# Group-norm prologue: image batches regrouped, a PSUM bank given to each batch's averages, and the DVE and Pool start-up work reordered

A Trainium2 kernel in raw Bass, reviewed for correctness before it was run.

## The reference

~~~python
import numpy as np
import jax
import jax.numpy as jnp
def _softmax(x, axis=-1):
    return jax.nn.softmax(x, axis=axis)
def _gelu(x):
    return jax.nn.gelu(x, approximate=True)
def _silu(x):
    return jax.nn.silu(x)
def _sigmoid(x):
    return jax.nn.sigmoid(x)
def _layernorm(x, axis=-1, eps=1e-05):
    m = jnp.mean(x, axis=axis, keepdims=True)
    v = jnp.var(x, axis=axis, keepdims=True)
    return (x - m) / jnp.sqrt(v + eps)
def _scatter_add(tgt, idx, src, axis=0):
    return tgt.at[idx].add(src)
def _segment_sum(src, seg, n):
    return jax.ops.segment_sum(src, seg, n)
kernel_name = 'mk_conv_preact_d1_conv_nchw256_r2_446599'
def setup_inputs(seed: int=0):
    np.random.seed(seed)
    _w = jnp.asarray
    def _rec_inputs():
        import jax
        import jax.numpy as jnp
        _gk = jax.random.key(seed)
        x = 7.22e-05 + 1 * jax.random.normal(jax.random.fold_in(_gk, 1), (8, 128, 32, 32), jnp.float32)
        return x
    x = _rec_inputs()
    def _L0_conv_setup():
        import jax, jax.numpy as jnp
        import numpy as np
        from jax import lax
        B, C, H, W = (8, 128, 32, 32)
        def _conv1d(x, w, b):
            y = lax.conv_general_dilated(x, w, (1,), ((1, 1),), dimension_numbers=('NCH', 'OIH', 'NCH'))
            return y + b[None, :, None]
        def _gru_step(x, h, wih, whh):
            gi = x @ wih.T
            gh = h @ whh.T
            ir, iz, i_n = jnp.split(gi, 3, axis=-1)
            hr, hz, h_n = jnp.split(gh, 3, axis=-1)
            r = jax.nn.sigmoid(ir + hr)
            z = jax.nn.sigmoid(iz + hz)
            n = jnp.tanh(i_n + r * h_n)
            return (1.0 - z) * n + z * h
        def _direction(xs, wih, whh, cw, cb):
            T, b, c, L = xs.shape
            def step(h, xr):
                xi = xr.transpose(0, 2, 1).reshape(b * L, c)
                out = _gru_step(xi, h, wih, whh)
                ctx = out.reshape(b, L, c).transpose(0, 2, 1)
                h_new = jnp.tanh(_conv1d(ctx, cw, cb)).transpose(0, 2, 1).reshape(b * L, c)
                return (h_new, ctx)
            h0 = jnp.zeros((b * L, c), xs.dtype)
            _, ctxs = lax.scan(step, h0, xs)
            return ctxs
        key = jax.random.key(seed)
        ks = jax.random.split(key, 20)
        s = 1.0 / np.sqrt(C)
        d = {'x': jax.random.normal(ks[0], (B, C, H, W), jnp.float32)}
        names = ['d', 'u', 'l', 'r']
        for i, nm in enumerate(names):
            d[f'wih_{nm}'] = jax.random.normal(ks[1 + 4 * i], (3 * C, C), jnp.float32) * s
            d[f'whh_{nm}'] = jax.random.normal(ks[2 + 4 * i], (3 * C, C), jnp.float32) * s
            d[f'cw_{nm}'] = jax.random.normal(ks[3 + 4 * i], (C, C, 3), jnp.float32) * s
            d[f'cb_{nm}'] = jnp.zeros((C,), jnp.float32)
        d['w_comb'] = jax.random.normal(ks[17], (C, 4 * C), jnp.float32) * (1.0 / np.sqrt(4 * C))
        d['b_comb'] = jnp.zeros((C,), jnp.float32)
        return d
    _L0_conv_all = _L0_conv_setup()
    _L0_conv_in = {k: v for k, v in _L0_conv_all.items() if k in ('wih_d', 'whh_d', 'cw_d', 'cb_d', 'wih_u', 'whh_u', 'cw_u', 'cb_u', 'wih_l', 'whh_l', 'cw_l', 'cb_l', 'wih_r', 'whh_r', 'cw_r', 'cb_r', 'w_comb', 'b_comb')}
    del _L0_conv_all
    return {'x': x, 'L0_conv_wih_d': _L0_conv_in['wih_d'], 'L0_conv_whh_d': _L0_conv_in['whh_d'], 'L0_conv_cw_d': _L0_conv_in['cw_d'], 'L0_conv_cb_d': _L0_conv_in['cb_d'], 'L0_conv_wih_u': _L0_conv_in['wih_u'], 'L0_conv_whh_u': _L0_conv_in['whh_u'], 'L0_conv_cw_u': _L0_conv_in['cw_u'], 'L0_conv_cb_u': _L0_conv_in['cb_u'], 'L0_conv_wih_l': _L0_conv_in['wih_l'], 'L0_conv_whh_l': _L0_conv_in['whh_l'], 'L0_conv_cw_l': _L0_conv_in['cw_l'], 'L0_conv_cb_l': _L0_conv_in['cb_l'], 'L0_conv_wih_r': _L0_conv_in['wih_r'], 'L0_conv_whh_r': _L0_conv_in['whh_r'], 'L0_conv_cw_r': _L0_conv_in['cw_r'], 'L0_conv_cb_r': _L0_conv_in['cb_r'], 'L0_conv_w_comb': _L0_conv_in['w_comb'], 'L0_conv_b_comb': _L0_conv_in['b_comb']}
def reference(x, L0_conv_wih_d, L0_conv_whh_d, L0_conv_cw_d, L0_conv_cb_d, L0_conv_wih_u, L0_conv_whh_u, L0_conv_cw_u, L0_conv_cb_u, L0_conv_wih_l, L0_conv_whh_l, L0_conv_cw_l, L0_conv_cb_l, L0_conv_wih_r, L0_conv_whh_r, L0_conv_cw_r, L0_conv_cb_r, L0_conv_w_comb, L0_conv_b_comb):
    import jax
    import jax.numpy as jnp
    def _L0_conv_ref(x, wih_d, whh_d, cw_d, cb_d, wih_u, whh_u, cw_u, cb_u, wih_l, whh_l, cw_l, cb_l, wih_r, whh_r, cw_r, cb_r, w_comb, b_comb):
        import jax, jax.numpy as jnp
        import numpy as np
        from jax import lax
        B, C, H, W = (8, 128, 32, 32)
        def _conv1d(x, w, b):
            y = lax.conv_general_dilated(x, w, (1,), ((1, 1),), dimension_numbers=('NCH', 'OIH', 'NCH'))
            return y + b[None, :, None]
        def _gru_step(x, h, wih, whh):
            gi = x @ wih.T
            gh = h @ whh.T
            ir, iz, i_n = jnp.split(gi, 3, axis=-1)
            hr, hz, h_n = jnp.split(gh, 3, axis=-1)
            r = jax.nn.sigmoid(ir + hr)
            z = jax.nn.sigmoid(iz + hz)
            n = jnp.tanh(i_n + r * h_n)
            return (1.0 - z) * n + z * h
        def _direction(xs, wih, whh, cw, cb):
            T, b, c, L = xs.shape
            def step(h, xr):
                xi = xr.transpose(0, 2, 1).reshape(b * L, c)
                out = _gru_step(xi, h, wih, whh)
                ctx = out.reshape(b, L, c).transpose(0, 2, 1)
                h_new = jnp.tanh(_conv1d(ctx, cw, cb)).transpose(0, 2, 1).reshape(b * L, c)
                return (h_new, ctx)
            h0 = jnp.zeros((b * L, c), xs.dtype)
            _, ctxs = lax.scan(step, h0, xs)
            return ctxs
        b, c, h, w = x.shape
        xs_h = x.transpose(2, 0, 1, 3)
        ctx_above = _direction(xs_h, wih_d, whh_d, cw_d, cb_d).transpose(1, 2, 0, 3)
        ctx_below = _direction(xs_h[::-1], wih_u, whh_u, cw_u, cb_u)[::-1].transpose(1, 2, 0, 3)
        xs_w = x.transpose(3, 0, 1, 2)
        _unused_left = _direction(xs_w, wih_l, whh_l, cw_l, cb_l)
        ctx_left = _direction(xs_w[::-1], wih_r, whh_r, cw_r, cb_r)[::-1].transpose(1, 2, 3, 0)
        ctx_right = jnp.zeros_like(ctx_left)
        context_map = jnp.concatenate([ctx_above, ctx_below, ctx_left, ctx_right], axis=1)
        out = jnp.einsum('bchw,oc->bohw', context_map, w_comb) + b_comb[None, :, None, None]
        return out
    def _gn(v, G=32, eps=1e-05):
        B_, C_, H_, W_ = v.shape
        g = v.reshape(B_, G, C_ // G, H_, W_)
        m = jnp.mean(g, axis=(2, 3, 4), keepdims=True)
        s = jnp.var(g, axis=(2, 3, 4), keepdims=True)
        return ((g - m) / jnp.sqrt(s + eps)).reshape(v.shape)
    def _ln_c(v, eps=1e-06):
        m = jnp.mean(v, axis=1, keepdims=True)
        s = jnp.var(v, axis=1, keepdims=True)
        return (v - m) / jnp.sqrt(s + eps)
    def _ln_t(v, eps=1e-05):
        m = jnp.mean(v, axis=-1, keepdims=True)
        s = jnp.var(v, axis=-1, keepdims=True)
        return (v - m) / jnp.sqrt(s + eps)
    def _to_tokens(v):
        B_, C_, H_, W_ = v.shape
        return v.reshape(B_, C_, H_ * W_).transpose(0, 2, 1)
    def _from_tokens(t, like):
        B_, C_, H_, W_ = like.shape
        return t.transpose(0, 2, 1).reshape(B_, C_, H_, W_)
    x = x + _L0_conv_ref(_gn(x), L0_conv_wih_d, L0_conv_whh_d, L0_conv_cw_d, L0_conv_cb_d, L0_conv_wih_u, L0_conv_whh_u, L0_conv_cw_u, L0_conv_cb_u, L0_conv_wih_l, L0_conv_whh_l, L0_conv_cw_l, L0_conv_cb_l, L0_conv_wih_r, L0_conv_whh_r, L0_conv_cw_r, L0_conv_cb_r, L0_conv_w_comb, L0_conv_b_comb)
    return x
_drawn_inputs = setup_inputs
def setup_inputs(seed=0):
    import zlib
    import numpy as np
    out = dict(_drawn_inputs(seed))
    spreads = {'L0_conv_cb_d': (0.0, 0.1),
     'L0_conv_cb_u': (0.0, 0.272),
     'L0_conv_cb_l': (0.0, 0.1),
     'L0_conv_cb_r': (0.0, 0.1),
     'L0_conv_b_comb': (0.0, 0.1)}
    factors = {}
    for name, (base, spread) in spreads.items():
        noise = np.random.default_rng([zlib.crc32(name.encode()), seed]).standard_normal(out[name].shape)
        drawn = base * np.exp(spread * noise) if base else spread * noise
        out[name] = jnp.asarray(drawn.astype(out[name].dtype))
    for name, factor in factors.items():
        out[name] = (out[name] * factor).astype(out[name].dtype)
    return out
~~~

## The kernel before

This version passed the check below.

~~~python
import concourse.bass as bass
import concourse.mybir as mybir
B, C, H, W = 8, 128, 32, 32
GROUPS = 32
GROUP_C = C // GROUPS
LINE = W
STEPS = H
COLS = B * LINE
PAD = LINE + 2
SPACE = H * W
DIRS = 3
GATES = 3
TAPS = 3
DIR_BLOCKS = 2 * GATES + TAPS
BLOCKS = DIRS + DIRS * DIR_BLOCKS
SETS = 2 * DIRS + 1
EPS = 1e-5
ACT_SCALE = 512.0
W_TOP = 2.0 ** 14
LEAST_SUM = 2.0 ** -100
HI, LO = 0, 1
COMB = DIRS
OUT_COLS = 512
CHUNK_ROWS = OUT_COLS // W
CHUNKS_B = SPACE // OUT_COLS
RING = 4
BATCHES = ((0, 4), (4, 7), (7, 8))
def build(nc, x_d, w_d, bias_d, out_d):
    from contextlib import ExitStack
    f32, f16, i32 = mybir.dt.float32, mybir.dt.float16, mybir.dt.int32
    ALU, ACT, AX = mybir.AluOpType, mybir.ActivationFunctionType, mybir.AxisListType
    with ExitStack() as ctx:
        def sb(name, shape, dt):
            return ctx.enter_context(nc.sbuf_tensor(name, shape, dt))
        def sem(name):
            return ctx.enter_context(nc.semaphore(name))
        def per_dir(name):
            return [sem(f"{name}_{k}") for k in range(DIRS)]
        ctx_store = [sb(f"ctx_store_{k}", [C, 2, STEPS, B, PAD], f16) for k in range(DIRS)]
        x_rows = sb("x_rows", [C, 2, H, B, W], f16)
        x_col = sb("x_col", [C, 2, B, H], f16)
        x32 = sb("x32", [C, B, H, W], f32)
        w_parts = sb("w_parts", [C, 2, BLOCKS, C], f16)
        rz = [sb(f"rz_{k}", [C, 2, COLS], f32) for k in range(DIRS)]
        npre = [sb(f"npre_{k}", [C, COLS], f32) for k in range(DIRS)]
        nval = [sb(f"nval_{k}", [C, COLS], f32) for k in range(DIRS)]
        hval = [sb(f"hval_{k}", [C, COLS], f32) for k in range(DIRS)]
        context = [sb(f"context_{k}", [C, B, PAD], f32) for k in range(DIRS)]
        h_parts = [sb(f"h_parts_{k}", [C, 2, COLS], f16) for k in range(DIRS)]
        biases = sb("biases", [C, DIRS + 1], f32)
        abs_sum = sb("abs_sum", [C, SETS], f32)
        allsum = sb("allsum", [C, SETS], f32)
        pow2 = sb("pow2", [C, SETS], f32)
        w_scale = sb("w_scale", [C, SETS], f32)
        descale = sb("descale", [C, SETS], f32)
        first_sigmoid = sb("first_sigmoid", [C, 1], f32)
        group_avg = sb("group_avg", [C, C], f32)
        stats = sb("stats", [C, B, CHUNKS_B, 6], f32)
        meanvar = sb("meanvar", [C, B, 2], f32)
        gmean = sb("gmean", [C, B], f32)
        dev = sb("dev", [C, B], f32)
        gvar = sb("gvar", [C, B], f32)
        minus_half = sb("minus_half", [C, B], f32)
        inv_std = sb("inv_std", [C, B], f32)
        x_scale = sb("x_scale", [C, B], f32)
        x_shift = sb("x_shift", [C, B], f32)
        def two_images(k, part):
            lines = slice(STEPS // 2, STEPS) if k == 0 else slice(0, STEPS // 2)
            return ctx_store[k][:, part, lines, :, :].rearrange("p t b l -> p (t b l)")[:, 0:4 * SPACE] \
                .bitcast(f32).rearrange("p (i h w) -> p i h w", i=2, h=H)
        x_norm = [two_images(k, part)[:, i, :, :] for k in (0, 2) for part in range(2) for i in range(2)]
        w32 = ctx_store[1][:].rearrange("p a t b l -> p (a t b l)")[:, 0:2 * BLOCKS * C] \
            .bitcast(f32).rearrange("p (n c) -> p n c", n=BLOCKS)
        magnitudes = ctx_store[2][:].rearrange("p a t b l -> p (a t b l)")[:, 0:2 * BLOCKS * C] \
            .bitcast(f32).rearrange("p (n c) -> p n c", n=BLOCKS)
        y_sb = x_rows[:].rearrange("p a h b w -> p (a h b w)").bitcast(f32) \
            .rearrange("p (n s) -> p n s", n=B * CHUNKS_B)
        def bank(name):
            return ctx.enter_context(nc.psum_tensor(name, [C, 512], f32))
        rz_bank = [bank(f"rz_bank_{k}") for k in range(DIRS)]
        n_bank = [bank(f"n_bank_{k}") for k in range(DIRS)]
        conv_bank = [bank(f"conv_bank_{i}") for i in range(2)]
        y_bank = [rz_bank[0], n_bank[0], rz_bank[1], n_bank[1]]
        w_loaded = [sem(f"w_loaded_{k}") for k in range(DIRS + 1)]
        bias_loaded = sem("bias_loaded")
        x_loaded = [sem(f"x_loaded_{b}") for b in range(B)]
        pool_built = sem("pool_built")
        sides_zero = sem("sides_zero")
        stats_done = sem("stats_done")
        aggr_done = sem("aggr_done")
        mean_avg = sem("mean_avg")
        dve_chain = sem("dve_chain")
        spread_done = sem("spread_done")
        var_avg = sem("var_avg")
        var_eps = sem("var_eps")
        pow_done = sem("pow_done")
        x_factor = sem("x_factor")
        x_normed = sem("x_normed")
        x_normed_act = sem("x_normed_act")
        x_hi_done = sem("x_hi_done")
        x_lo_pool = sem("x_lo_pool")
        x_lo_dve = sem("x_lo_dve")
        rest_hi_done = sem("rest_hi_done")
        rest_lo_done = sem("rest_lo_done")
        x_col_done = sem("x_col_done")
        sum_done = sem("sum_done")
        allsum_done = sem("allsum_done")
        scale_done = sem("scale_done")
        w_scaled = sem("w_scaled")
        w_hi_done = sem("w_hi_done")
        w_lo_done = sem("w_lo_done")
        rz_ready = per_dir("rz_ready")
        n_ready = per_dir("n_ready")
        conv_ready = per_dir("conv_ready")
        sig_done = per_dir("sig_done")
        rh_done = per_dir("rh_done")
        npre_done = per_dir("npre_done")
        n_done = per_dir("n_done")
        zn_done = per_dir("zn_done")
        ctx_done = per_dir("ctx_done")
        ctx_hi_done = per_dir("ctx_hi_done")
        ctx_lo_done = per_dir("ctx_lo_done")
        h_done = per_dir("h_done")
        h_hi_done = per_dir("h_hi_done")
        h_lo_done = per_dir("h_lo_done")
        y_ready = sem("y_ready")
        x_biased = sem("x_biased")
        y_summed = sem("y_summed")
        y_stored = sem("y_stored")
        def line(k, step):
            return step if k == 0 else step * -1 + (STEPS - 1)
        def lagged(t, j, lag):
            return (j - lag) % DIRS, t + (j - lag) // DIRS
        def exists(step, last=STEPS - 1):
            return not isinstance(step, int) or 0 <= step <= last
        def is_first(step):
            return isinstance(step, int) and step == 0
        def blocks(eng, block):
            for t in (0, 1):
                for j in range(DIRS):
                    block(t, j)
            with eng.Fori(2, STEPS - 1) as t:
                for j in range(DIRS):
                    block(t, j)
            for t in (STEPS - 1, STEPS):
                for j in range(DIRS):
                    block(t, j)
        def ahead(eng, *operands):
            for x in operands:
                if isinstance(x, int):
                    continue
                if isinstance(x, bass.AP):
                    eng.lower_ap(x)
                else:
                    eng.compute_val(x)
        def context_lines(k, s, part):
            return ctx_store[k][:, part, line(k, s), :, :].rearrange("p b l -> p (b l)")
        def w_block(part, k, n):
            return w_parts[:, part, DIRS + k * DIR_BLOCKS + n, :]
        def gate_scale(k):
            return descale[:, k:k + 1]
        def residual(c):
            b, part = divmod(c, CHUNKS_B)
            return x32[:, b, part * CHUNK_ROWS:(part + 1) * CHUNK_ROWS, :].rearrange("p h w -> p (h w)")
        def conv_scale(k):
            return descale[:, DIRS + k:DIRS + k + 1]
        def edge_rows(ap):
            return ap.rearrange("p (g r) w -> p g r w", r=EDGE)[:, 0:H // EDGE:H // EDGE - 1, :, :]
        def last_columns(ap):
            return ap[:, EDGE:H - EDGE, W - LAST_COLS:W]
        def rest(ap):
            return ap[:, EDGE:H - EDGE, 0:W - LAST_COLS]
        block = ctx.enter_context(nc.Block())
        @block.sync
        def _(sp):
            for k in list(range(DIRS)) + [COMB]:
                lo, hi = (DIRS + k * DIR_BLOCKS, DIRS + (k + 1) * DIR_BLOCKS) if k != COMB else (0, DIRS)
                sp.dma_start(w32[:, lo:hi, :], w_d[:, lo * C:hi * C].rearrange("p (n c) -> p n c", c=C)) \
                    .then_inc(w_loaded[k], 16)
            for b in range(B):
                sp.dma_start(x32[:, b, :, :], x_d[b, :, :, :]).then_inc(x_loaded[b], 16)
            sp.dma_start(biases[:], bias_d).then_inc(bias_loaded, 16)
            for c in range(B * CHUNKS_B):
                b, part = divmod(c, CHUNKS_B)
                sp.wait_ge(y_summed, c + 1)
                sp.dma_start(out_d[b, :, part * CHUNK_ROWS:(part + 1) * CHUNK_ROWS, :]
                             .rearrange("c h w -> c (h w)"), y_sb[:, c, :]) \
                    .then_inc(y_stored, 16)
            sp.wait_ge(y_stored, 16 * B * CHUNKS_B)
        @block.gpsimd
        def _(pool):
            nc.gpsimd.memset(minus_half[:], -0.5)
            nc.gpsimd.memset(group_avg[:], 1.0 / GROUP_C).then_inc(pool_built, 1)
            groups = group_avg[:].rearrange("p (g c) -> p g c", g=GROUPS)
            pool.wait_ge(pool_built, 1)
            nc.gpsimd.affine_select(out=groups, in_=groups, compare_op=ALU.is_ge, fill=0.0, base=0,
                                    pattern=[[-GROUP_C, GROUPS], [0, GROUP_C]],
                                    channel_multiplier=1).then_inc(pool_built, 1)
            pool.wait_ge(pool_built, 2)
            nc.gpsimd.affine_select(out=groups, in_=groups, compare_op=ALU.is_ge, fill=0.0,
                                    base=GROUP_C - 1, pattern=[[GROUP_C, GROUPS], [0, GROUP_C]],
                                    channel_multiplier=-1).then_inc(pool_built, 1)
            for k in range(DIRS):
                nc.gpsimd.memset(context[k][:, :, 0:PAD:PAD - 1], 0.0).then_inc(sides_zero, 1)
            pool.wait_ge(sum_done, SETS)
            nc.gpsimd.partition_all_reduce(allsum[:], abs_sum[:], C, bass.bass_isa.ReduceOp.max) \
                .then_inc(allsum_done, 1)
            def inverse_deviation(n):
                first, end = BATCHES[n]
                pool.wait_ge(var_eps, n + 1)
                nc.gpsimd.tensor_tensor(out=inv_std[:, first:end], in0=gvar[:, first:end],
                                        in1=minus_half[:, first:end], op=ALU.pow).then_inc(pow_done, 1)
            def weights_lo(s):
                _, lo, hi = WEIGHT_SETS[s]
                pool.wait_ge(w_hi_done, s + 1)
                nc.gpsimd.tensor_tensor(out=w_parts[:, LO, lo:hi, :], in0=w32[:, lo:hi, :],
                                        in1=w_parts[:, HI, lo:hi, :], op=ALU.subtract) \
                    .then_inc(w_lo_done, 1)
            def image_lo(b, cells, hi_ready, value, done):
                pool.wait_ge(hi_ready, value)
                nc.gpsimd.tensor_tensor(out=cells(x_rows[:, LO, :, b, :]), in0=cells(x_norm[b]),
                                        in1=cells(x_rows[:, HI, :, b, :]), op=ALU.subtract).then_inc(done, 1)
            for s in range(4):
                weights_lo(s)
            inverse_deviation(0)
            for s in range(4, COMB_SET):
                weights_lo(s)
            inverse_deviation(1)
            for b in range(POOL_IMAGES):
                for cells in (edge_rows, last_columns):
                    image_lo(b, cells, x_hi_done, b + 1, x_lo_pool)
                if b == 0:
                    inverse_deviation(2)
            for b in range(B):
                if b < WHOLE_IMAGES:
                    image_lo(b, rest, x_hi_done, b + 1, rest_lo_done)
                else:
                    image_lo(b, rest, rest_hi_done, b - WHOLE_IMAGES + 1, rest_lo_done)
            weights_lo(COMB_SET)
        @block.scalar
        def _(act):
            act.wait_ge(pool_built, 1)
            nc.scalar.activation(first_sigmoid[:], minus_half[:, 0:1], ACT.Sigmoid)
            for k in range(DIRS + 1):
                act.wait_ge(w_loaded[k], 16)
                for n, lo, hi in WEIGHT_SETS[2 * k:2 * k + 2]:
                    nc.scalar.activation(magnitudes[:, lo:hi, :], w32[:, lo:hi, :], ACT.Abs,
                                         accum_out=abs_sum[:, n:n + 1]).then_inc(sum_done, 1)
            act.wait_ge(scale_done, 1)
            def scale_weights(s):
                n, lo, hi = WEIGHT_SETS[s]
                nc.scalar.activation(w32[:, lo:hi, :], w32[:, lo:hi, :], ACT.Copy,
                                     scale=w_scale[:, n:n + 1]).then_inc(w_scaled, 1)
            def weights_hi(s):
                _, lo, hi = WEIGHT_SETS[s]
                act.wait_ge(w_scaled, s + 1)
                nc.scalar.activation(w_parts[:, HI, lo:hi, :], w32[:, lo:hi, :], ACT.Copy) \
                    .then_inc(w_hi_done, 1)
            def normalise(b):
                act.wait_ge(x_factor, 1)
                nc.scalar.activation(x_norm[b], x32[:, b, :, :], ACT.Identity,
                                     bias=x_shift[:, b:b + 1], scale=x_scale[:, b:b + 1]) \
                    .then_inc(x_normed_act, 1)
            def image_hi(b):
                if b < ACT_IMAGES:
                    act.wait_ge(x_normed_act, b + 1)
                else:
                    act.wait_ge(x_normed, b - ACT_IMAGES + 1)
                if b < WHOLE_IMAGES:
                    nc.scalar.activation(x_rows[:, HI, :, b, :], x_norm[b], ACT.Copy).then_inc(x_hi_done, 1)
                else:
                    nc.scalar.activation(edge_rows(x_rows[:, HI, :, b, :]), edge_rows(x_norm[b]), ACT.Copy)
                    nc.scalar.activation(last_columns(x_rows[:, HI, :, b, :]), last_columns(x_norm[b]),
                                         ACT.Copy).then_inc(x_hi_done, 1)
            scale_weights(0)
            for s in range(COMB_SET):
                if s + 1 < COMB_SET:
                    scale_weights(s + 1)
                else:
                    normalise(0)
                weights_hi(s)
            for b in range(B):
                if b + 1 < ACT_IMAGES:
                    normalise(b + 1)
                image_hi(b)
            act.wait_ge(bias_loaded, 16)
            act.wait_ge(x_lo_pool, 2 * POOL_IMAGES)
            act.wait_ge(x_lo_dve, 2 * (B - POOL_IMAGES))
            act.wait_ge(sides_zero, DIRS)
            def column(s):
                nc.scalar.activation(x_col[:], x_rows[:, :, :, :, line(2, s)].rearrange("p a h b -> p a b h"),
                                     ACT.Copy).then_inc(x_col_done, 1)
            def gates(k, s):
                act.wait_ge(rz_ready[k], s + 1)
                nc.scalar.activation(rz[k][:].rearrange("p g c -> p (g c)"), rz_bank[k][:],
                                     ACT.Sigmoid, scale=gate_scale(k)).then_inc(sig_done[k], 1)
            def new_value(k, s):
                if is_first(s):
                    act.wait_ge(n_ready[k], 1)
                    nc.scalar.activation(nval[k][:], n_bank[k][:, 0:COLS], ACT.Tanh,
                                         scale=gate_scale(k)).then_inc(n_done[k], 1)
                else:
                    act.wait_ge(npre_done[k], s)
                    nc.scalar.activation(nval[k][:], npre[k][:], ACT.Tanh).then_inc(n_done[k], 1)
            def hidden(k, s):
                act.wait_ge(conv_ready[k], s + 1)
                nc.scalar.activation(hval[k][:], conv_bank[k % 2][:, 0:COLS], ACT.Tanh,
                                     bias=biases[:, k:k + 1], scale=conv_scale(k)).then_inc(h_done[k], 1)
            def context_hi(k, s):
                act.wait_ge(ctx_done[k], s + 1)
                nc.scalar.activation(context_lines(k, s, HI), context[k][:].rearrange("p b l -> p (b l)"),
                                     ACT.Copy, scale=ACT_SCALE).then_inc(ctx_hi_done[k], 1)
            def hidden_hi(k, s):
                act.wait_ge(h_done[k], s + 1)
                nc.scalar.activation(h_parts[k][:, HI, :], hval[k][:], ACT.Copy, scale=ACT_SCALE) \
                    .then_inc(h_hi_done[k], 1)
            def steps(t, j):
                now, nxt, before = lagged(t, j, 0), lagged(t, j, -1), lagged(t, j, 1)
                starting = is_first(t)
                if exists(now[1]):
                    ahead(act, now[1], now[1] + 1, line(*now) * (B * PAD))
                    new_value(*now)
                if exists(before[1], STEPS - 2) and not starting:
                    hidden(*before)
                if exists(nxt[1]):
                    gates(*nxt)
                if exists(now[1]):
                    context_hi(*now)
                if exists(before[1], STEPS - 2):
                    if starting:
                        hidden(*before)
                    hidden_hi(*before)
                if j == DIRS - 1 and exists(t + 1):
                    if isinstance(t, int) and t == 1:
                        act.wait_ge(w_lo_done, SETS)
                        act.wait_ge(rest_lo_done, B)
                    column(t + 1)
            column(0)
            scale_weights(COMB_SET)
            weights_hi(COMB_SET)
            gates(0, 0)
            blocks(act, steps)
            for c in range(B * CHUNKS_B):
                nc.scalar.activation(residual(c), residual(c), ACT.Identity,
                                     bias=biases[:, DIRS:DIRS + 1]).then_inc(x_biased, 1)
        @block.vector
        def _(dve):
            chained = [0]
            def chain(instruction):
                chained[0] += 1
                instruction.then_inc(dve_chain, 1)
                dve.wait_ge(dve_chain, chained[0])
            def image_stats(b):
                dve.wait_ge(x_loaded[b], 16)
                for i in range(CHUNKS_B):
                    rows = slice(i * CHUNK_ROWS, (i + 1) * CHUNK_ROWS)
                    nc.vector.bn_stats(out=stats[:, b, i, :],
                                       in_=x32[:, b, rows, :].rearrange("p h w -> p (h w)")) \
                        .then_inc(stats_done, 1)
                dve.wait_ge(stats_done, CHUNKS_B * (b + 1))
                nc.vector.bn_aggr(out=meanvar[:, b, :], in_=stats[:, b, :, :].rearrange("p i s -> p (i s)")) \
                    .then_inc(aggr_done, 1)
            def spread(n):
                ims = slice(*BATCHES[n])
                dve.wait_ge(mean_avg, n + 1)
                chain(nc.vector.tensor_copy(gmean[:, ims], conv_bank[0][:, ims]))
                chain(nc.vector.tensor_tensor(out=dev[:, ims], in0=meanvar[:, ims, 0], in1=gmean[:, ims],
                                              op=ALU.subtract))
                chain(nc.vector.tensor_tensor(out=dev[:, ims], in0=dev[:, ims], in1=dev[:, ims], op=ALU.mult))
                nc.vector.tensor_tensor(out=dev[:, ims], in0=dev[:, ims], in1=meanvar[:, ims, 1],
                                        op=ALU.add).then_inc(spread_done, 1)
            def variance(n):
                first, end = BATCHES[n]
                dve.wait_ge(var_avg, n + 1)
                nc.vector.tensor_scalar(gvar[:, first:end], conv_bank[0][:, B + first:B + end], EPS, None,
                                        ALU.add).then_inc(var_eps, 1)
            def factor(n):
                ims = slice(*BATCHES[n])
                dve.wait_ge(pow_done, n + 1)
                chain(nc.vector.tensor_scalar(x_scale[:, ims], inv_std[:, ims], ACT_SCALE, None, ALU.mult))
            def normalise(b):
                nc.vector.tensor_scalar(x_norm[b].rearrange("p h w -> p (h w)"),
                                        x32[:, b, :, :].rearrange("p h w -> p (h w)"),
                                        gmean[:, b:b + 1], x_scale[:, b:b + 1],
                                        ALU.subtract, ALU.mult).then_inc(x_normed, 1)
            def x_lo(b):
                dve.wait_ge(x_hi_done, b + 1)
                for cells in (edge_rows, last_columns):
                    nc.vector.tensor_tensor(out=cells(x_rows[:, LO, :, b, :]), in0=cells(x_norm[b]),
                                            in1=cells(x_rows[:, HI, :, b, :]),
                                            op=ALU.subtract).then_inc(x_lo_dve, 1)
            def weight_scales():
                dve.wait_ge(allsum_done, 1)
                chain(nc.vector.tensor_scalar(allsum[:], allsum[:], LEAST_SUM, None, ALU.max))
                chain(nc.vector.tensor_scalar(pow2[:].bitcast(i32), allsum[:].bitcast(i32), 0x7F800000, None,
                                              ALU.bitwise_and))
                chain(nc.vector.tensor_scalar(descale[:], pow2[:], 1.0 / (W_TOP * ACT_SCALE), None, ALU.mult))
                chain(nc.vector.reciprocal(w_scale[:], pow2[:]))
                nc.vector.tensor_scalar(w_scale[:], w_scale[:], W_TOP, None, ALU.mult).then_inc(scale_done, 1)
            image_stats(0)
            weight_scales()
            for b in range(1, 4):
                image_stats(b)
            spread(0)
            image_stats(4)
            variance(0)
            image_stats(5)
            factor(0)
            nc.vector.scalar_tensor_tensor(x_shift[:, 0:ACT_IMAGES], gmean[:, 0:ACT_IMAGES], -1.0,
                                           x_scale[:, 0:ACT_IMAGES], ALU.mult, ALU.mult).then_inc(x_factor, 1)
            image_stats(6)
            spread(1)
            normalise(3)
            variance(1)
            image_stats(7)
            spread(2)
            factor(1)
            normalise(4)
            variance(2)
            normalise(5)
            normalise(6)
            factor(2)
            normalise(7)
            for b in range(POOL_IMAGES, B):
                x_lo(b)
            for b in range(WHOLE_IMAGES, B):
                nc.vector.tensor_copy(rest(x_rows[:, HI, :, b, :]), rest(x_norm[b])).then_inc(rest_hi_done, 1)
            def lines(ap):
                return ap.rearrange("p (b l) -> p b l", b=B)
            def blend(k, s):
                zh, z = rz[k][:, 0, :], rz[k][:, 1, :]
                dve.wait_ge(n_done[k], s + 1)
                if is_first(s):
                    dve.wait_ge(sig_done[k], 1)
                nc.vector.scalar_tensor_tensor(nval[k][:], z, 1.0, nval[k][:], ALU.subtract,
                                               ALU.mult).then_inc(zn_done[k], 1)
                dve.wait_ge(zn_done[k], s + 1)
                if is_first(s):
                    nc.vector.tensor_scalar(context[k][:, :, 1:1 + LINE], lines(nval[k][:]), -1.0, None,
                                            ALU.mult).then_inc(ctx_done[k], 1)
                else:
                    nc.vector.tensor_tensor(out=context[k][:, :, 1:1 + LINE], in0=lines(zh),
                                            in1=lines(nval[k][:]), op=ALU.subtract).then_inc(ctx_done[k], 1)
            def reset_hidden(k, s):
                dve.wait_ge(sig_done[k], s + 1)
                dve.wait_ge(n_ready[k], s + 1)
                nc.vector.scalar_tensor_tensor(npre[k][:], n_bank[k][:, COLS:2 * COLS], gate_scale(k),
                                               rz[k][:, 0, :], ALU.mult, ALU.mult).then_inc(rh_done[k], 1)
            def context_lo(k, s):
                dve.wait_ge(ctx_hi_done[k], s + 1)
                nc.vector.scalar_tensor_tensor(
                    context_lines(k, s, LO), context[k][:].rearrange("p b l -> p (b l)"), ACT_SCALE,
                    context_lines(k, s, HI), ALU.mult, ALU.subtract).then_inc(ctx_lo_done[k], 1)
            def tanh_argument(k, s):
                dve.wait_ge(rh_done[k], s)
                nc.vector.scalar_tensor_tensor(npre[k][:], n_bank[k][:, 0:COLS], gate_scale(k),
                                               npre[k][:], ALU.mult, ALU.add).then_inc(npre_done[k], 1)
            def hidden_lo(k, s):
                dve.wait_ge(h_hi_done[k], s + 1)
                nc.vector.scalar_tensor_tensor(h_parts[k][:, LO, :], hval[k][:], ACT_SCALE,
                                               h_parts[k][:, HI, :], ALU.mult,
                                               ALU.subtract).then_inc(h_lo_done[k], 1)
            def z_times_h(k):
                nc.vector.tensor_tensor(out=rz[k][:, 0, :], in0=rz[k][:, 1, :], in1=hval[k][:], op=ALU.mult)
            def steps(t, j):
                now, nxt, before = lagged(t, j, 0), lagged(t, j, -1), lagged(t, j, 1)
                if exists(now[1]):
                    ahead(dve, now[1] + 1, context_lines(*now, HI), context_lines(*now, LO))
                    blend(*now)
                if exists(nxt[1]) and not is_first(nxt[1]):
                    reset_hidden(*nxt)
                if exists(now[1]):
                    context_lo(*now)
                if exists(nxt[1]) and not is_first(nxt[1]):
                    tanh_argument(*nxt)
                if exists(before[1], STEPS - 2):
                    hidden_lo(*before)
                if exists(nxt[1]) and not is_first(nxt[1]):
                    z_times_h(nxt[0])
            dve.wait_ge(sides_zero, DIRS)
            blocks(dve, steps)
            for c in range(B * CHUNKS_B):
                dve.wait_ge(x_biased, c + 1)
                dve.wait_ge(y_ready, c + 1)
                nc.vector.scalar_tensor_tensor(y_sb[:, c, :], y_bank[c % RING][:],
                                               descale[:, 2 * DIRS:2 * DIRS + 1], residual(c),
                                               ALU.mult, ALU.add).then_inc(y_summed, 1)
        @block.tensor
        def _(pe):
            pe.wait_ge(pool_built, 3)
            for n, (first, end) in enumerate(BATCHES):
                pe.wait_ge(aggr_done, end)
                nc.tensor.matmul(conv_bank[0][:, first:end], group_avg[:], meanvar[:, first:end, 0],
                                 start=True, stop=True).then_inc(mean_avg, 1)
                pe.wait_ge(spread_done, n + 1)
                nc.tensor.matmul(conv_bank[0][:, B + first:B + end], group_avg[:], dev[:, first:end],
                                 start=True, stop=True).then_inc(var_avg, 1)
            def passes(out, k, n, parts, hi_or_lo, start=False, stop=False):
                last = nc.tensor.matmul(out, w_block(HI, k, n), parts(hi_or_lo), start=start,
                                        stop=stop and hi_or_lo == LO, skip_group_check=True)
                if hi_or_lo == HI:
                    last = nc.tensor.matmul(out, w_block(LO, k, n), parts(HI), start=False, stop=False,
                                            skip_group_check=True)
                return last
            def input_products(k, s):
                first = is_first(s)
                def x_parts(part):
                    store = x_col if k == 2 else x_rows[:, :, line(k, s), :, :]
                    return store[:, part, :, :].rearrange("p b l -> p (b l)")
                ahead(pe, s, x_parts(HI), x_parts(LO))
                if k == 2:
                    pe.wait_ge(x_col_done, s + 1)
                if not first:
                    pe.wait_ge(sig_done[k], s)
                for gate in range(2):
                    out = rz_bank[k][:, gate * COLS:(gate + 1) * COLS]
                    passes(out, k, gate, x_parts, HI, start=gate == 0)
                    last = passes(out, k, gate, x_parts, LO, stop=first and gate == 1)
                if first:
                    last.then_inc(rz_ready[k], 1)
                elif isinstance(s, int) and s == 1:
                    pe.wait_ge(n_done[k], 1)
                else:
                    pe.wait_ge(npre_done[k], s - 1)
                passes(n_bank[k][:, 0:COLS], k, 2, x_parts, HI, start=True)
                last = passes(n_bank[k][:, 0:COLS], k, 2, x_parts, LO, stop=first)
                if first:
                    last.then_inc(n_ready[k], 1)
            def hidden_products(k, s):
                def parts(part):
                    return h_parts[k][:, part, :]
                pe.wait_ge(h_hi_done[k], s)
                for gate in range(2):
                    passes(rz_bank[k][:, gate * COLS:(gate + 1) * COLS], k, GATES + gate, parts, HI)
                pe.wait_ge(h_lo_done[k], s)
                for gate in range(2):
                    last = passes(rz_bank[k][:, gate * COLS:(gate + 1) * COLS], k, GATES + gate, parts, LO,
                                  stop=gate == 1)
                last.then_inc(rz_ready[k], 1)
                passes(n_bank[k][:, COLS:2 * COLS], k, GATES + 2, parts, HI)
                passes(n_bank[k][:, COLS:2 * COLS], k, GATES + 2, parts, LO, stop=True) \
                    .then_inc(n_ready[k], 1)
            def convolution(k, s):
                out = conv_bank[k % 2][:, 0:COLS].rearrange("p (b l) -> p b l", b=B)
                def tap_lines(part, tap):
                    return ctx_store[k][:, part, line(k, s), :, tap:tap + LINE]
                ahead(pe, s + 1, *(tap_lines(part, tap) for part in (HI, LO) for tap in range(TAPS)))
                pe.wait_ge(ctx_hi_done[k], s + 1)
                if k == 2:
                    pe.wait_ge(h_done[0], s + 1)
                elif not is_first(s):
                    pe.wait_ge(h_done[1 if k == 1 else 2], s)
                for part in (HI, LO):
                    if part == LO:
                        pe.wait_ge(ctx_lo_done[k], s + 1)
                    for tap in range(TAPS):
                        last = passes(out, k, 2 * GATES + tap,
                                      lambda p: tap_lines(p, tap), part, start=part == HI and tap == 0, stop=tap == TAPS - 1)
                last.then_inc(conv_ready[k], 1)
            def chunk_part(c, k):
                b, part = divmod(c, CHUNKS_B)
                rows = slice(part * CHUNK_ROWS, (part + 1) * CHUNK_ROWS)
                out = y_bank[c % RING][:].rearrange("p (h w) -> p h w", h=CHUNK_ROWS)
                def ctx_part(p):
                    if k == 2:
                        cells = slice(1 + part * CHUNK_ROWS, 1 + (part + 1) * CHUNK_ROWS)
                        return ctx_store[2][:, p, :, b, cells].rearrange("p w h -> p h w")
                    return ctx_store[k][:, p, rows, b, 1:1 + LINE]
                nc.tensor.matmul(out, w_parts[:, HI, k, :], ctx_part(HI), start=k == 0, stop=False,
                                 skip_group_check=True)
                nc.tensor.matmul(out, w_parts[:, LO, k, :], ctx_part(HI), start=False, stop=False,
                                 skip_group_check=True)
                return nc.tensor.matmul(out, w_parts[:, HI, k, :], ctx_part(LO), start=False, stop=k == DIRS - 1,
                                        skip_group_check=True)
            def steps(t, j):
                k, s = lagged(t, j, 2)
                if exists(s, STEPS - 2):
                    convolution(k, s)
                if j == 2 and isinstance(t, int) and t == STEPS - 1:
                    pe.wait_ge(w_lo_done, SETS)
                    pe.wait_ge(npre_done[0], STEPS - 1)
                    pe.wait_ge(ctx_lo_done[0], STEPS)
                    for c in (0, 1):
                        chunk_part(c, 0)
                k, s = lagged(t, j, 0)
                if exists(s) and not is_first(s):
                    hidden_products(k, s)
                if isinstance(t, int) and (t, j) == (1, 2):
                    pe.wait_ge(rest_lo_done, B)
                k, s = lagged(t, j, -1)
                if exists(s):
                    input_products(k, s)
            pe.wait_ge(w_lo_done, COMB_SET)
            pe.wait_ge(x_lo_dve, 2)
            for _ in range(WARM_PRODUCTS):
                nc.tensor.matmul(rz_bank[2][:], w_block(HI, 0, 0),
                                 w_parts[:, HI, DIRS:DIRS + OUT_COLS // C, :].rearrange("p n c -> p (n c)"),
                                 start=True, stop=True, skip_group_check=True)
            pe.wait_ge(x_lo_pool, 2 * POOL_IMAGES)
            pe.wait_ge(x_lo_dve, 2 * (B - POOL_IMAGES))
            pe.wait_ge(var_eps, len(BATCHES))
            input_products(0, 0)
            blocks(pe, steps)
            for c in (2, 3):
                pe.wait_ge(npre_done[1], STEPS - 1)
                chunk_part(c, 0)
            pe.wait_ge(ctx_lo_done[1], STEPS)
            for c in range(RING):
                chunk_part(c, 1)
            pe.wait_ge(ctx_lo_done[2], STEPS)
            for c in range(RING):
                chunk_part(c, 2).then_inc(y_ready, 1)
            for c in range(RING, B * CHUNKS_B):
                pe.wait_ge(y_summed, c - RING + 1)
                for k in range(DIRS):
                    last = chunk_part(c, k)
                last.then_inc(y_ready, 1)
def _weight_sets():
    sets = []
    for k in range(DIRS):
        first = DIRS + k * DIR_BLOCKS
        conv = first + 2 * GATES
        sets += [(k, first, conv), (DIRS + k, conv, first + DIR_BLOCKS)]
    return sets + [(2 * DIRS, 0, DIRS)]
WEIGHT_SETS = _weight_sets()
COMB_SET = SETS - 1
WARM_PRODUCTS = 8
EDGE = 4
LAST_COLS = 2
WHOLE_IMAGES = 6
ACT_IMAGES = 3
POOL_IMAGES = 3
def kernel(**inputs):
    import numpy as np
    import concourse.bacc as bacc
    from concourse.bass_utils import run_bass_kernel_spmd
    blocks = [np.asarray(inputs["L0_conv_w_comb"]).T.reshape(DIRS + 1, C, C)[:DIRS]
              .transpose(1, 0, 2).reshape(C, DIRS * C)]
    for d in ("d", "u", "r"):
        blocks.append(np.asarray(inputs[f"L0_conv_wih_{d}"]).T)
        blocks.append(np.asarray(inputs[f"L0_conv_whh_{d}"]).T)
        blocks.append(np.asarray(inputs[f"L0_conv_cw_{d}"]).transpose(1, 2, 0).reshape(C, TAPS * C))
    arrays = {
        "x": np.ascontiguousarray(inputs["x"]),
        "weights": np.ascontiguousarray(np.concatenate(blocks, axis=1)),
        "biases": np.ascontiguousarray(np.stack(
            [np.asarray(inputs[n]) for n in ("L0_conv_cb_d", "L0_conv_cb_u", "L0_conv_cb_r", "L0_conv_b_comb")],
            axis=1)),
    }
    nc = bacc.Bacc("TRN2", target_bir_lowering=False, num_devices=1)
    aps = [nc.dram_tensor(f"{n}_dram", a.shape, mybir.dt.from_np(a.dtype), kind="ExternalInput").ap()
           for n, a in arrays.items()]
    out = nc.dram_tensor("out_dram", (B, C, H, W), mybir.dt.float32, kind="ExternalOutput").ap()
    build(nc, *aps, out)
    return run_bass_kernel_spmd(nc, [{f"{n}_dram": a for n, a in arrays.items()}], core_ids=[0]).results[0]["out_dram"]
~~~

## The change

The group-norm statistics are averaged over channel groups by small PE products in three image batches. The change makes the first batch exactly the three images that ScalarE normalises, so `x_factor` can be raised sooner. It also gives each batch its own PSUM bank, so PE can write the next batch's means while VectorE still reads the previous variances. The Pool and VectorE start-up sequences are rearranged, and the first inverse deviation is computed earlier relative to the weight splitting.

~~~diff
--- before.py
+++ after.py
@@ -23,9 +23,9 @@
 OUT_COLS = 512
 CHUNK_ROWS = OUT_COLS // W
 CHUNKS_B = SPACE // OUT_COLS
 RING = 4
-BATCHES = ((0, 4), (4, 7), (7, 8))
+BATCHES = ((0, 3), (3, 7), (7, 8))
 def build(nc, x_d, w_d, bias_d, out_d):
     from contextlib import ExitStack
     f32, f16, i32 = mybir.dt.float32, mybir.dt.float16, mybir.dt.int32
     ALU, ACT, AX = mybir.AluOpType, mybir.ActivationFunctionType, mybir.AxisListType
@@ -80,8 +80,9 @@
         rz_bank = [bank(f"rz_bank_{k}") for k in range(DIRS)]
         n_bank = [bank(f"n_bank_{k}") for k in range(DIRS)]
         conv_bank = [bank(f"conv_bank_{i}") for i in range(2)]
         y_bank = [rz_bank[0], n_bank[0], rz_bank[1], n_bank[1]]
+        avg_bank = [conv_bank[0], conv_bank[1], n_bank[2]]
         w_loaded = [sem(f"w_loaded_{k}") for k in range(DIRS + 1)]
         bias_loaded = sem("bias_loaded")
         x_loaded = [sem(f"x_loaded_{b}") for b in range(B)]
         pool_built = sem("pool_built")
@@ -219,19 +220,23 @@
             def image_lo(b, cells, hi_ready, value, done):
                 pool.wait_ge(hi_ready, value)
                 nc.gpsimd.tensor_tensor(out=cells(x_rows[:, LO, :, b, :]), in0=cells(x_norm[b]),
                                         in1=cells(x_rows[:, HI, :, b, :]), op=ALU.subtract).then_inc(done, 1)
-            for s in range(4):
-                weights_lo(s)
-            inverse_deviation(0)
-            for s in range(4, COMB_SET):
-                weights_lo(s)
-            inverse_deviation(1)
-            for b in range(POOL_IMAGES):
+            def image_early(b):
                 for cells in (edge_rows, last_columns):
                     image_lo(b, cells, x_hi_done, b + 1, x_lo_pool)
-                if b == 0:
-                    inverse_deviation(2)
+            weights_lo(0)
+            weights_lo(1)
+            inverse_deviation(0)
+            weights_lo(2)
+            weights_lo(3)
+            weights_lo(4)
+            weights_lo(5)
+            inverse_deviation(1)
+            image_early(0)
+            inverse_deviation(2)
+            image_early(1)
+            image_early(2)
             for b in range(B):
                 if b < WHOLE_IMAGES:
                     image_lo(b, rest, x_hi_done, b + 1, rest_lo_done)
                 else:
@@ -362,18 +367,18 @@
                     .then_inc(aggr_done, 1)
             def spread(n):
                 ims = slice(*BATCHES[n])
                 dve.wait_ge(mean_avg, n + 1)
-                chain(nc.vector.tensor_copy(gmean[:, ims], conv_bank[0][:, ims]))
+                chain(nc.vector.tensor_copy(gmean[:, ims], avg_bank[n][:, ims]))
                 chain(nc.vector.tensor_tensor(out=dev[:, ims], in0=meanvar[:, ims, 0], in1=gmean[:, ims],
                                               op=ALU.subtract))
                 chain(nc.vector.tensor_tensor(out=dev[:, ims], in0=dev[:, ims], in1=dev[:, ims], op=ALU.mult))
                 nc.vector.tensor_tensor(out=dev[:, ims], in0=dev[:, ims], in1=meanvar[:, ims, 1],
                                         op=ALU.add).then_inc(spread_done, 1)
             def variance(n):
                 first, end = BATCHES[n]
                 dve.wait_ge(var_avg, n + 1)
-                nc.vector.tensor_scalar(gvar[:, first:end], conv_bank[0][:, B + first:B + end], EPS, None,
+                nc.vector.tensor_scalar(gvar[:, first:end], avg_bank[n][:, B + first:B + end], EPS, None,
                                         ALU.add).then_inc(var_eps, 1)
             def factor(n):
                 ims = slice(*BATCHES[n])
                 dve.wait_ge(pow_done, n + 1)
@@ -398,32 +403,36 @@
                 chain(nc.vector.reciprocal(w_scale[:], pow2[:]))
                 nc.vector.tensor_scalar(w_scale[:], w_scale[:], W_TOP, None, ALU.mult).then_inc(scale_done, 1)
             image_stats(0)
             weight_scales()
-            for b in range(1, 4):
-                image_stats(b)
+            image_stats(1)
+            image_stats(2)
             spread(0)
+            image_stats(3)
+            variance(0)
             image_stats(4)
-            variance(0)
-            image_stats(5)
             factor(0)
             nc.vector.scalar_tensor_tensor(x_shift[:, 0:ACT_IMAGES], gmean[:, 0:ACT_IMAGES], -1.0,
                                            x_scale[:, 0:ACT_IMAGES], ALU.mult, ALU.mult).then_inc(x_factor, 1)
+            image_stats(5)
             image_stats(6)
             spread(1)
-            normalise(3)
+            image_stats(7)
             variance(1)
-            image_stats(7)
             spread(2)
             factor(1)
+            normalise(3)
+            variance(2)
             normalise(4)
-            variance(2)
             normalise(5)
             normalise(6)
             factor(2)
             normalise(7)
-            for b in range(POOL_IMAGES, B):
-                x_lo(b)
+            x_lo(3)
+            x_lo(4)
+            x_lo(5)
+            x_lo(6)
+            x_lo(7)
             for b in range(WHOLE_IMAGES, B):
                 nc.vector.tensor_copy(rest(x_rows[:, HI, :, b, :]), rest(x_norm[b])).then_inc(rest_hi_done, 1)
             def lines(ap):
                 return ap.rearrange("p (b l) -> p b l", b=B)
@@ -489,12 +498,12 @@
         def _(pe):
             pe.wait_ge(pool_built, 3)
             for n, (first, end) in enumerate(BATCHES):
                 pe.wait_ge(aggr_done, end)
-                nc.tensor.matmul(conv_bank[0][:, first:end], group_avg[:], meanvar[:, first:end, 0],
+                nc.tensor.matmul(avg_bank[n][:, first:end], group_avg[:], meanvar[:, first:end, 0],
                                  start=True, stop=True).then_inc(mean_avg, 1)
                 pe.wait_ge(spread_done, n + 1)
-                nc.tensor.matmul(conv_bank[0][:, B + first:B + end], group_avg[:], dev[:, first:end],
+                nc.tensor.matmul(avg_bank[n][:, B + first:B + end], group_avg[:], dev[:, first:end],
                                  start=True, stop=True).then_inc(var_avg, 1)
             def passes(out, k, n, parts, hi_or_lo, start=False, stop=False):
                 last = nc.tensor.matmul(out, w_block(HI, k, n), parts(hi_or_lo), start=start,
                                         stop=stop and hi_or_lo == LO, skip_group_check=True)
~~~

## The check

The check is the build for the chip, then a run in the instruction-level simulator with its race detector on. The run must end, and the outputs must be finite and agree with the reference within bounds. The ways it can end:

A. it passes
B. a data race: two accesses to the same memory (SBUF, PSUM or DRAM) that nothing orders, a PSUM bank conflict among them
C. a semaphore race: a wait that different increments can meet, or an increment or clear that is not ordered with a wait and can change what the wait sees
D. deadlock or hang: instructions wait on each other for ever, whether the build finds the cycle, the simulator stops, or the run times out
E. NaN or inf turns up in an output or on the way
F. wrong values: finite, but they differ from the reference by more than the check allows
G. a read of memory that was never written or still holds another tile's data, or an access out of bounds
H. the build refuses the kernel: no space, an operand or instruction that the hardware rules do not allow, or a check of the builder such as low-precision accumulation
I. the chip stops the program with an error

## The review, before the run

**PSUM banks, the riskiest area.** `avg_bank = [conv_bank[0], conv_bank[1], n_bank[2]]` aliases banks that the recurrence uses later.
- Within a batch, PE writes columns `first:end` and raises `mean_avg`. DVE copies them in a chained `tensor_copy`. PE writes `B+first:B+end` only after `pe.wait_ge(spread_done, n + 1)`. DVE reads those only after `var_avg`. PE and DVE therefore alternate on a bank.
- Across batches, the new order issues `image_stats(7)` before `variance(1)`. The eighth `aggr_done` can thus let PE write batch 2's mean while DVE reads batch 1's variance. With one shared bank that would be a collision. Here the write goes to `n_bank[2]` and the read is of `conv_bank[1]`, so they are separate.
- Batch 1's mean waits for `aggr_done` 7, which comes after `variance(0)` in DVE order, and it uses another bank anyway.
- The warm products write `rz_bank[2]`, which is not an averaging bank.
- The first recurrence product follows `pe.wait_ge(var_eps, len(BATCHES))`, a wait for 3. Every variance read is finished before `n_bank[2]` or either convolution bank is written again.
- Every averaging product has `start=True, stop=True`. The second product clears written-bits but not data, and nothing accumulates onto the means. The PSUM page of the Trainium skill says the clear covers bits only.

**Columns and batch membership.** The batches 0:3, 3:7 and 7:8 cover all eight images once.
- DVE reads exactly the columns PE wrote: 0:3 and 8:11, 3:7 and 11:15, then 7:8 and 15:16. No unwritten PSUM is read.
- `x_shift[:, 0:ACT_IMAGES]` needs images 0–2, and `factor(0)` supplies exactly those.
- `normalise(3)` now belongs to batch 1 and has been moved after `factor(1)`, where 4, 5 and 6 already stood. `normalise(7)` follows `factor(2)`. Leaving image 3 at its old place would have read an unwritten `x_scale`.

**Same-engine visibility.** The `gmean`, `dev` and `x_scale` steps that DVE reads back go through `chain`, which waits after each instruction. `meanvar` is read after `mean_avg`, and PE raises that only after waiting on `aggr_done` for the batch's end. Writing `x_scale[:, 3:7]` while ScalarE reads columns 0–2 does not overlap.

**Counts.**
- `stats_done` is awaited at 2, 4, …, 16 with images still in order 0–7.
- `mean_avg`, `spread_done`, `var_avg`, `var_eps` and `pow_done` each rise three times, in order, from one engine, and are awaited at 1, 2, 3.
- `x_normed` rises for images 3–7 in order, which matches `b - ACT_IMAGES + 1`.
- `w_lo_done` still reaches 6 before the combination set and 7 after it.
- `x_lo_pool` gets 6 and `x_lo_dve` gets 10, as awaited.

**Deadlock.**
- `factor(0)` needs Pool's first power, which sits behind `weights_lo(1)` and so needs `w_hi_done` 2. ScalarE supplies that before its `normalise(0)` waits on `x_factor`.
- `weights_lo(5)` needs `w_hi_done` 6, issued after that `normalise(0)`. By then `x_factor` depends on nothing further from Pool.
- Pool's second power needs `variance(1)`, which depends only on DVE and PE once the first power and the image loads are done. DVE's `factor(1)` then waits for it.
- The third power follows `image_early(0)`, which needs only `x_hi_done` 1 from a ScalarE-normalised image. `variance(2)` precedes `factor(2)` on DVE. No cycle appears.

**Aliased SBUF.** `magnitudes` under `x_norm[4]` and `x_norm[5]` is closed by `sum_done`, then `allsum_done`, then `weight_scales`. `w32` and the `x_norm` views keep their later guards: `w_lo_done` at 7 and `rest_lo_done` at 8.

**Operands and numerics.** Product widths 3, 4 and 1 at odd fp32 offsets resemble those used before (3 and 1 wide, column 7). The arithmetic per image is unchanged.

The place that deserves the least trust is the overlap of batch 2's mean product with `variance(1)`. The separate banks close it.

A 95%, B 2%, C 0.5%, D 1%, E 0.2%, F 0.6%, G 0.4%, H 0.2%, I 0.1%.

Forecast: A

## The result

The version passed the check.

## An earlier try

An earlier version of this change failed with a data race:

~~~text
PsumBankConflict: PSUM bank conflict (core 0): PE WRITE(conv_bank_0) and the earlier DVE READ(conv_bank_0) both use PSUM bank 6, partitions 0-31, and nothing orders them: the earlier instruction is DVE instruction #41 and engine PE is only synchronized with DVE instructions through #40. Two engines may not access one 2048-byte PSUM bank within the same 32-partition quadrant at the same time, reads included and whether or not their bytes overlap (here partitions 0-127 on DVE and 0-127 on PE): the bank is one single-ported RAM per partition and the hardware does not arbitrate. On trn2 the NEFF runs to completion and NRT reports TRAINIUM_NC_ERROR_TYPE_PSUM_COLLISION (NRT_EXEC_COMPLETED_WITH_ERR, code 1004), a colliding read can return corrupted data and a colliding Activation or DVE write is mostly dropped; measured for every pairing of a PE write, an Activation read or write and a DVE read or write in one block, clean across quadrants and across banks. Order the two with a semaphore wait, or put them on different banks. (neuron-cc's scheduler fences such pairs, in a pass concourse does not run; Tile serializes the accesses to each PSUM bank.)
[cut]
~~~

From that version to this one:

~~~diff
--- before.py
+++ after.py
@@ -81,6 +81,7 @@
         n_bank = [bank(f"n_bank_{k}") for k in range(DIRS)]
         conv_bank = [bank(f"conv_bank_{i}") for i in range(2)]
         y_bank = [rz_bank[0], n_bank[0], rz_bank[1], n_bank[1]]
+        avg_bank = [conv_bank[0], conv_bank[1], n_bank[2]]
         w_loaded = [sem(f"w_loaded_{k}") for k in range(DIRS + 1)]
         bias_loaded = sem("bias_loaded")
         x_loaded = [sem(f"x_loaded_{b}") for b in range(B)]
@@ -367,7 +368,7 @@
             def spread(n):
                 ims = slice(*BATCHES[n])
                 dve.wait_ge(mean_avg, n + 1)
-                chain(nc.vector.tensor_copy(gmean[:, ims], conv_bank[0][:, ims]))
+                chain(nc.vector.tensor_copy(gmean[:, ims], avg_bank[n][:, ims]))
                 chain(nc.vector.tensor_tensor(out=dev[:, ims], in0=meanvar[:, ims, 0], in1=gmean[:, ims],
                                               op=ALU.subtract))
                 chain(nc.vector.tensor_tensor(out=dev[:, ims], in0=dev[:, ims], in1=dev[:, ims], op=ALU.mult))
@@ -376,7 +377,7 @@
             def variance(n):
                 first, end = BATCHES[n]
                 dve.wait_ge(var_avg, n + 1)
-                nc.vector.tensor_scalar(gvar[:, first:end], conv_bank[0][:, B + first:B + end], EPS, None,
+                nc.vector.tensor_scalar(gvar[:, first:end], avg_bank[n][:, B + first:B + end], EPS, None,
                                         ALU.add).then_inc(var_eps, 1)
             def factor(n):
                 ims = slice(*BATCHES[n])
@@ -498,10 +499,10 @@
             pe.wait_ge(pool_built, 3)
             for n, (first, end) in enumerate(BATCHES):
                 pe.wait_ge(aggr_done, end)
-                nc.tensor.matmul(conv_bank[0][:, first:end], group_avg[:], meanvar[:, first:end, 0],
+                nc.tensor.matmul(avg_bank[n][:, first:end], group_avg[:], meanvar[:, first:end, 0],
                                  start=True, stop=True).then_inc(mean_avg, 1)
                 pe.wait_ge(spread_done, n + 1)
-                nc.tensor.matmul(conv_bank[0][:, B + first:B + end], group_avg[:], dev[:, first:end],
+                nc.tensor.matmul(avg_bank[n][:, B + first:B + end], group_avg[:], dev[:, first:end],
                                  start=True, stop=True).then_inc(var_avg, 1)
             def passes(out, k, n, parts, hi_or_lo, start=False, stop=False):
                 last = nc.tensor.matmul(out, w_block(HI, k, n), parts(hi_or_lo), start=start,
~~~

## Which parts matter

Each of these was run through the same check:

- the change without its part at lines 27 to 27 (from `BATCHES = ((0, 4), (4, 7), (7, 8))`) of the kernel before: deadlocked ("DeadlockException: Deadlock detected! / simulate(): machine quiescent with 65 timeline(s) still parked — deadlock: /   core 0 I-116: parked on SemWait { wait: SyncWait { sync_type: semaphore, id: 121, ant_name: Some("var_eps"), wait_mode: sem_ge_imm, wait_value: Some(1), wait_reg: None }, receive_overhead_ns: 35 }")
- the change without its part at lines 366 to 366 (from `chain(nc.vector.tensor_copy(gmean[:, ims], conv_bank[0][:, ims]))`) of the kernel before: read memory that it had not written, or went out of bounds ("RuntimeError: Attempt to read data for psum tensor conv_bank_0 (id: 7) accessed memory that's uninitialized")

## Why

**Batch 2's mean against batch 1's variance read.** This is the place that failed in the earlier try.
- VectorE runs `image_stats(7)` before `variance(1)`. The eighth `aggr_done` lets PE pass `pe.wait_ge(aggr_done, end)` for batch 2 while `variance(1)` may still be reading PSUM.
- Count VectorE's compute instructions from 1, with 3 per `image_stats`. Image 0 and the five weight-scale steps end at 8, images 1 and 2 at 14, `spread(0)` at 18, image 3 at 21, `variance(0)` at 22.
- Image 4 ends at 25, `factor(0)` at 26, `x_shift` at 27, images 5 and 6 at 33, `spread(1)` at 37, `image_stats(7)` at 40. `variance(1)` is 41.
- The earlier try's report names "DVE instruction #41" and says PE is synchronized "through #40". That fits this pair: a PE write and an unordered DVE read in `conv_bank_0`.
- The kernel before had `variance(1)` ahead of `image_stats(7)`, so the same wait covered the read.
- Now `avg_bank = [conv_bank[0], conv_bank[1], n_bank[2]]` puts the read in `conv_bank[1]` and the write in `n_bank[2]`. The accesses may overlap in time but share no bank.
- Batch 0 against batch 1 did not need separate banks. `variance(0)` is instruction 22, and the seventh `aggr_done` comes from instruction 33.

**All users of `avg_bank[n]` must move together.** With the copy in `spread` left on `conv_bank[0]`, the run stopped on an uninitialized read of `conv_bank_0`. Batch 0 writes only columns 0:3 and 8:11 there, so batch 1's copy of 3:7 finds nothing written. Batch 0 itself would not show the slip, because `avg_bank[0]` is `conv_bank[0]`. The same slip in `variance` or in one PE product was not run.

**Batch ends against the VectorE order.** `spread(0)` now follows `image_stats(2)`, which supplies the third `aggr_done`. Likewise `spread(1)` follows `image_stats(6)` and `spread(2)` follows `image_stats(7)`.
- With the old `BATCHES`, the run deadlocked. In VectorE's code, `spread(0)` and its `dve.wait_ge(mean_avg, n + 1)` stand before `image_stats(3)`. PE raises `mean_avg` only after `aggr_done` reaches 4, and the fourth increment is in `image_stats(3)`.
- VectorE therefore waits for PE, and PE waits for an instruction later in VectorE's own stream.
- The printed waiter, on `var_eps` at 1, is Pool's `inverse_deviation(0)`, which is downstream of the cycle.

**The Pool order.** `inverse_deviation(0)` stands after `weights_lo(1)` and before `weights_lo(5)`. ScalarE issues `weights_hi(5)` after `normalise(0)`, which waits for `x_factor`, which needs the first power. Moving the first power behind `weights_lo(5)` would close a cycle (not run).

**The scale columns.** Image 3 is now in batch 1, and `normalise(3)` follows `factor(1)`, which is chained. At its old place, before `factor(1)`, it would read an unwritten `x_scale` column (not run).

**Later use of the banks.** `pe.wait_ge(var_eps, len(BATCHES))` holds the recurrence until all three variance reads are done. The warm products before that wait use `rz_bank[2]`, which carries no averages.

**Not settled.** The runs shown do not test the Pool reorder or the moved `normalise` calls alone. Nothing shown says whether the start-up became faster.

## On a chip

The pass shows an order or a separate bank for every PSUM pair that the detector checks, but it gives no chip timing, so any gain in start-up time remains open; nothing shown measures it. The ScalarE page of the Trainium skill says activation tables are approximations with per-function error, and whether the simulator reproduces those errors is not shown.

## The review in hindsight

The forecast was right, and the deciding step was the line "The eighth `aggr_done` can thus let PE write batch 2's mean while DVE reads batch 1's variance. With one shared bank that would be a collision." The earlier try failed on just that pair, and the review closed it with the right two banks.

One gap is real. The deadlock section traces Pool and ScalarE but never compares each batch's end with the place of its `spread` on VectorE. It says the second power needs `variance(1)`, "which depends only on DVE and PE", and leaves the DVE–PE loop itself untraced. The run with the old `BATCHES` deadlocked exactly there. Comparing 3, 7 and 8 with the preceding `image_stats` calls would have closed it.

## What to carry to other kernels

When instructions are reordered on one engine, check which old accesses were ordered only by their place before a semaphore increment. Here, moving an increment ahead of a PSUM read exposed a bank conflict, and a separate bank removed it.
When a batch table sets a wait's threshold, compare each threshold with the increments that stand before the dependent wait in code order.
When a buffer becomes one per batch, check every reader and writer beyond the first batch, where the old and new names may still be the same memory.
